# A change to a kernel

A Trainium2 kernel in raw Bass. Each change is traced through the code before it is run; then its result is given, and at the end why.

## The inputs

From the reference program:

~~~python
kernel_name = 'mk_xattn_ffn_d2_seqx_r4_321b9f'
~~~

The reference program's inputs, by name, type and shape:

~~~text
x: float32 [4, 512, 512]
ctx_2048: float32 [4, 64, 512]
mask_BxS2_bk0: bool [4, 64]
L0_ffn_ln1_w: float32 [512]
L0_ffn_ln2_w: float32 [512]
L0_ffn_kv_d_w: float32 [512, 128]
L0_ffn_q_d_w: float32 [512, 128]
L0_ffn_k_u_w: float32 [128, 256]
L0_ffn_v_u_w: float32 [128, 512]
L0_ffn_q_u_w: float32 [128, 256]
L0_ffn_rope_k_w: float32 [512, 256]
L0_ffn_rope_q_w: float32 [128, 256]
L0_ffn_o_w: float32 [512, 512]
L0_ffn_sh_gate: float32 [512, 256]
L0_ffn_sh_up: float32 [512, 256]
L0_ffn_sh_down: float32 [256, 512]
L0_ffn_r_gate: float32 [7, 512, 256]
L0_ffn_r_up: float32 [7, 512, 256]
L0_ffn_r_down: float32 [7, 256, 512]
L0_ffn_router_w: float32 [512, 7]
L0_ffn_router_b: float32 [7]
L1_ffn_router_w: float32 [32, 512]
L1_ffn_w_gate: float32 [32, 512, 192]
L1_ffn_w_up: float32 [32, 512, 192]
L1_ffn_w_down: float32 [32, 192, 512]
~~~

## The kernel

This version passes the check below. Parts that the changes do not touch are left out, as marked.

~~~python
import math
from contextlib import ExitStack
import concourse.bass as bass
from concourse import mybir
F32, F32R, BF16, I32, U32, U8 = mybir.dt.float32, mybir.dt.float32r, mybir.dt.bfloat16, mybir.dt.int32, mybir.dt.uint32, mybir.dt.uint8
ALU, ACT, AX = mybir.AluOpType, mybir.ActivationFunctionType, mybir.AxisListType
P = 128
BATCH, SEQ, D = 4, 512, 512
TOKENS = BATCH * SEQ
TILES = TOKENS // P
TPB = SEQ // P
DC = D // P
KEYS = 64
HEADS, HD = 16, 32
ROT = HD // 2
LAT = 128
EPS = 1e-5
BLOCKS = TOKENS // P
RING = 4
GROUP = 8
SPLITS = 4
RESULTS = 4
# ... lines 23 to 42 left out
class Moe:
    def __init__(self, name, experts, routed, top, inner, scaling):
# ... lines 45 to 48 left out
        most = (TOKENS * top) // P + routed
# ... lines 50 to 54 left out
        self.loads = 16 * (2 + len(self.fc) + (self.tail > 0))
        self.up = 2 * inner
        self.cols = DC * self.up + len(self.fc) * D
        self.runs = self.first == 0
        self.entry = 1 if self.runs else 2
        self.width = D + (routed if self.runs else 0)
        self.slots = self.blocks * P
        self.spare = 2 * P if self.runs else P
# ... lines 63 to 74 left out
    def run(self, ins):
        self.did(ins)
        self.wait()
def hold(eng, sem, count, passed):
    eng.wait_ge(sem, count)
    eng.sem_inc(passed, 1)
def since(eng, sem, count):
    if not isinstance(count, int) or count > 0:
        eng.wait_ge(sem, count)
def tile_at(a, i):
    return a[:, bass.ds(i, 1), :].rearrange("p a n -> p (a n)")
def build(nc, a, out, stop=None, debug=None):
    ctx = ExitStack()
    def sb(name, shape, dt=F32):
        return ctx.enter_context(nc.sbuf_tensor(name, shape, dt))
    def sem(name):
        return ctx.enter_context(nc.semaphore(name))
    with ctx:
        m = {
# ... lines 94 to 96 left out
            "psum": ctx.enter_context(nc.psum_tensor("psum", [P, 8, 512], F32)),
# ... lines 98 to 102 left out
        for moe in (MOE0, MOE1):
            n = moe.name
            dram[n] = {
                "rows": nc.dram_tensor(f"{n}_rows", (TOKENS + moe.spare, moe.width), F32, kind="Internal").ap(),
                "sum": nc.dram_tensor(f"{n}_sum", (TOKENS + moe.spare, D), F32, kind="Internal").ap(),
                "other": nc.dram_tensor(f"{n}_other", (TOKENS + moe.spare, D), F32, kind="Internal").ap(),
                "slots": nc.dram_tensor(f"{n}_slots", (moe.slots + (P * P if moe.runs else 0), moe.entry), F32, kind="Internal").ap(),
            }
        dram["flipped"] = nc.dram_tensor("flipped", (BATCH - 2, P, DC * SEQ), F32, kind="Internal").ap()
        s_init = sem("tables_set")
        m["loaded"] = [sem(f"loaded{u}") for u in range(RING)]
        m["gathered"] = [sem(f"gathered{u}") for u in range(GROUP)]
        m["emptied"] = [sem(f"emptied{u}") for u in range(RESULTS)]
        m["tile_steps"] = {n: sem("tile_" + n) for n in "copied rt rth rts wh wl up silu hidden ht hts res".split()}
# ... lines 117 to 123 left out
        for name, shape, dt in [("shared_up", [P, DC, MOE0.up], F32), ("shared_down", [P, len(MOE0.fc), D], F32)] + \
                [(f"unit{u}", [P, DC * SEQ], F32R) for u in range(4)]:
# ... lines 126 to 137 left out
        m["w_up1"] = sb("moe1_w_up", [P, RING * DC, MOE1.up])
        m["w_down1"] = sb("moe1_w_down", [P, RING * len(MOE1.fc), D])
# ... lines 140 to 145 left out
def dump(nc, debug, d, before, moe):
    with nc.semaphore("dumped") as s, nc.Block(no_gpsimd_drain=True) as block:
# ... lines 148 to 154 left out
def keep_busy(nc, m, c, products, bank, half=False):
    rows = slice(P // 2, P) if half else slice(0, P)
    for _ in range(products):
        nc.tensor.matmul(m["psum"][rows, bank, :], c["ident"][:, rows], m["const"][:, 0:D], start=True, stop=True)
# ... lines 159 to 180 left out
def count(nc, steps, r, moe, c, before, masked):
# ... lines 182 to 201 left out
    nc.tensor.matmul(o, c["earlier"], r["mask"][:, :, :].rearrange("p t e -> p (t e)"), start=True, stop=False)
# ... lines 203 to 233 left out
def cross(nc, a, m, c, dram, s_init, x_first, mv, var, rstd, rms, weights):
    ctx = ExitStack()
    with ctx:
        def sb(name, shape, dt=F32):
            return ctx.enter_context(nc.sbuf_tensor("c_" + name, shape, dt))
        ps, ctx_sb = m["psum"], sb("ctx_sb", [P, BATCH, D])
# ... lines 240 to 253 left out
        S = {n: ctx.enter_context(nc.semaphore("c_" + n)) for n in
             ("const x_q x weights ones_set ctxt ctxts means means_out meaned var_q rstd_q xn xnt xnts s shift e p pt pts o "
              "var zeroed x_done x_saved dve pool").split()}
# ... lines 257 to 261 left out
        def _(sp):
# ... lines 263 to 269 left out
            for b in range(BATCH):
                sp.dma_start(x_of(b, slice(0, TPB - 1)), x_in[:, b, 0:TPB - 1, :]).then_inc(S["x"], 16)
            for dst, src in weights:
                sp.dma_start(dst, src).then_inc(S["weights"], 16)
            for moe in (MOE0, MOE1):
                d = dram[moe.name]
                sp.dma_start(d["slots"][0:moe.slots, :].rearrange("(b p) e -> b (p e)", p=P), a[moe.name + "_empty"]).then_inc(s_init, 16)
                for n in ("rows", "sum", "other"):
                    sp.dma_start(d[n][TOKENS:TOKENS + moe.spare, 0:D], a["zero_rows"][0:moe.spare, :]).then_inc(s_init, 16)
                if moe.runs:
                    sp.dma_start(d["rows"][TOKENS:TOKENS + moe.spare, D:moe.width], a["zero_rows"][:, 0:moe.routed]).then_inc(s_init, 16)
            zeros = a["zero_rows"][0:P, :].rearrange("p d -> (p d)").unsqueeze(0).to_broadcast([TILES, P * D])
            sp.dma_start(dram["moe1"]["other"][0:TOKENS, :].rearrange("(n p) d -> n (p d)", p=P), zeros).then_inc(s_init, 16)
            to = lambda b: dram["moe0"]["sum"][b * SEQ:(b + 1) * SEQ, :].rearrange("(t p) d -> p t d", p=P)
            for b in range(1, BATCH):
                sp.wait_ge(S["meaned"], (b + 1) * (TPB - 1))
                sp.dma_start(to(b)[:, 0:TPB - 1, :], x_of(b, slice(0, TPB - 1))).then_inc(S["x_saved"], 16)
# ... lines 287 to 293 left out
        def _(pool):
# ... lines 295 to 313 left out
            own.run(two_norms(g, own, m, var, mv, rstd, rms, slice(0, TPB)))
# ... lines 315 to 331 left out
        def _(dve):
            v = nc.vector
            own = Steps(dve, S["dve"], 0, m["passed"]["dve"])
            def stats_of(src, t, to):
                own.did(v.bn_stats(stats[:, t, :], src))
# ... lines 337 to 342 left out
            for b in range(BATCH):
                dve.wait_ge(S["ctxt"], b + 1)
                for g in range(GH):
                    rows = slice(g * HD, (g + 1) * HD)
# ... lines 347 to 356 left out
            for half in range(2):
                rows = slice(half * KEYS, (half + 1) * KEYS)
# ... lines 359 to 433 left out
SHARED_NAMES = "stash back whi wlo rhi rlo up silu product hid_hi hid_lo down res stored".split()
# ... lines 435 to 442 left out
def shared_products(nc, m, hi, lo, c, half, bank):
    cols = slice(half * MOE0.inner + c * P, half * MOE0.inner + (c + 1) * P)
    o, mm = m["psum"][:, bank, :], nc.tensor.matmul
    for k in range(DC):
        w_hi, w_lo = (w[:, cols] for w in shared_weight(m, k, False))
        mm(o, w_hi, hi[k], start=(k == 0), stop=False)
        mm(o, w_hi, lo[k], start=False, stop=False)
        last = mm(o, w_lo, hi[k], start=False, stop=(k == DC - 1))
    return last
def shared_result(nc, m, hid_hi, hid_lo, c, t, bank):
    rows, o, mm = slice(t * P, (t + 1) * P), m["psum"][:, bank, :], nc.tensor.matmul
# ... lines 454 to 457 left out
def front(nc, a, m, c, dram, s_init):
    ctx = ExitStack()
    with ctx:
        def sb(name, shape, dt=F32):
            return ctx.enter_context(nc.sbuf_tensor(name, shape, dt))
        def sem(name):
            return ctx.enter_context(nc.semaphore(name))
        ps, x = m["psum"], sb("x_sb", [P, TPB, D])
# ... lines 466 to 488 left out
        HALF = SEQ // 2
        q_hi, q_lo, k_hi, k_lo = (unit(m, u) for u in range(4))
        begin = nc.sbuf_base
        q_st, k_st = sb("q_st", [P, HEADS, HALF], F32R), sb("k_st", [P, HEADS, SEQ], F32R)
# ... lines 493 to 499 left out
        z_t = sb("z_t", [P, DC, SEQ])
# ... lines 501 to 503 left out
        kv_d, q_d = sb("kv_d", [LAT, SEQ]), sb("q_d", [LAT, SEQ])
# ... lines 505 to 508 left out
        prob = sb("prob", [P, 2, 2, SEQ])
# ... lines 510 to 513 left out
        hn_t = sb("hn_t", [P, DC, SEQ])
        last_t = nc.alloc_sbuf_tensor_at("last_t", [P, DC, SEQ], F32, offset=m["unit3_at"])
# ... lines 516 to 522 left out
        S = {n: sem("f_" + n) for n in names}
        light_in, heavy_in = [sem(f"f_light{k}") for k in range(DC)], [sem(f"f_heavy{k}") for k in range(DC)]
        m["spare_front"] = [s for n, s in S.items() if n != "scattered"]
        sh = m["shared"] = {n: m["early"].enter_context(nc.semaphore("sh_" + n, num=m["spare_cross"].pop().num)) for n in SHARED_NAMES}
        over = lambda name, shape, dt, at: nc.alloc_sbuf_tensor_at("o_" + name, shape, dt, offset=at)
        chunks = lambda t: [t[:, k, :] for k in range(t.shape[1])]
        SIZE = 4 * DC * SEQ
        saved = (v_sbs[0][:, :, :], qk[:, :, :, :].rearrange("p u h e -> p (u h e)").rearrange("p (c q) -> p c q", c=DC))
        raw = [chunks(t) for t in (*saved, hn_t, last_t)]
        lo = [chunks(over(f"lo{n}", [P, DC, SEQ], F32R, at)) for n, at in enumerate((v_at, qk_at, hn_t_at))] + [chunks(unit(m, 3))]
        hi = [chunks(over("hi0", [P, DC, SEQ], F32R, down_at)), chunks(k_st[:, 0:DC, :]), chunks(k_st[:, DC:2 * DC, :]),
              chunks(over("hi3", [P, DC, SEQ], F32R, m["shared_up_at"]))]
        m["last_rows"] = hi[BATCH - 1], lo[BATCH - 1]
        gate = chunks(over("gate", [P, 2, SEQ], F32, begin))
        hid, hid_lo = (chunks(over(name, [P, 2, SEQ], dt, begin + SIZE // 2)) for name, dt in (("hid", F32), ("hid_lo", F32R)))
        hid_hi = chunks(over("hid_hi", [P, 2, SEQ], F32R, begin + SIZE))
        k_at = begin + 2 * SIZE
        res = [over("res0", [P, TPB, D], F32, k_at + 2 * SIZE), prob[:, :, :, :].rearrange("p u e k -> p (u e) k"),
# ... lines 541 to 570 left out
        def bank_of(n, e):
            b, s = divmod(n, NS)
            return (b % 2, 2, 1 - b % 2)[(2 * (s - PHASE) + e) % 3] if is_wide(n) else (b + s) % 2
        def score_at(n, e, cols):
            at = 0 if is_wide(n) else e * HALF
            return ps[:, bank_of(n, e), at:at + cols]
# ... lines 577 to 580 left out
        def _(sp):
            to = lambda table, b: table[b * SEQ:(b + 1) * SEQ, :].rearrange("(t p) d -> p t d", p=P)
            def stack(k, half, landed):
                cols = slice(half * HALF, (half + 1) * HALF)
                heads, of_group = slice(k * GH, (k + 1) * GH), slice(k * HD, (k + 1) * HD)
                for u in range(len(q_parts)):
                    rows = slice(u * HD, (u + 1) * HD)
# ... lines 588 to 598 left out
            for b in range(BATCH):
# ... lines 600 to 603 left out
                if b == LAST:
# ... lines 605 to 607 left out
                    load_expert(sp, a, MOE0, 0, 0, m["shared_up"], m["shared_down"], m["loaded"])
# ... lines 609 to 640 left out
            def shared_out(n):
                sp.wait_ge(sh["res"], TPB * (n + 1))
                sp.dma_start(to(r0["other"], n), res[n][:, :, :]).then_inc(sh["stored"], 16)
            sp.wait_ge(S["hn"], TPB * BATCH)
            sp.dma_start(to(r0["rows"], LAST), hn(LAST)[:, :, :]).then_inc(S["rows_out"], 16)
            shared_out(0)
            sp.wait_ge(S["acc"], TPB * BATCH)
            sp.dma_start(to(r0["sum"], LAST), x[:, :, :]).then_inc(S["rows_out"], 16)
            shared_out(1)
            shared_out(2)
            sp.wait_ge(S["rows_out"], 32 * BATCH)
            sp.wait_ge(sh["stored"], 16 * LAST)
        @block.gpsimd
        def _(pool):
# ... lines 655 to 658 left out
            pool.sem_inc(S["sent"], 1)
            own = Steps(pool, S["scales"], 1)
            two_norms(g, own, m, var, mv, rstd, rms, slice(TPB, TILES)).then_inc(S["scales"], 1)
# ... lines 662 to 669 left out
            def slots_sent(b):
                pool.wait_ge(S["scattered"], 16 * SCATTERS * (b + 1))
                pool.sem_inc(S["sent"], 1)
# ... lines 673 to 687 left out
        def _(act):
# ... lines 689 to 738 left out
            def weight_piece(piece):
                if piece == 0:
                    act.wait_ge(m["loaded"][0], MOE0.loads)
# ... lines 742 to 753 left out
            def silu(n, j):
                act.wait_ge(sh["up"], 2 * n + j + 1)
# ... lines 756 to 759 left out
            def shared_out(n):
                for t in range(TPB):
                    act.wait_ge(sh["down"], n * TPB + t + 1)
                    sc.activation(res[n][:, t, :], ps[:, SHARED_BANKS[t // 2][t % 2], :], ACT.Copy, scale=1.0 / MOE0.scaling).then_inc(sh["res"], 1)
# ... lines 764 to 838 left out
            shared_out(0)
# ... lines 840 to 850 left out
            shared_out(1)
# ... lines 852 to 854 left out
            shared_out(2)
        @block.vector
        def _(dve):
# ... lines 858 to 893 left out
            def normed(b, t):
# ... lines 895 to 900 left out
                src = z if b > 0 else x
                own.run(v.tensor_scalar(z[:, t, :], src[:, t, :], mv[:, n, 0:1], rstd[:, n:n + 1], ALU.subtract, ALU.mult))
                v.scalar_tensor_tensor(z[:, t, :], z[:, t, :], rms[:, n:n + 1], ln1[:, :], ALU.mult, ALU.mult).then_inc(S["z"], 1)
            def queries_rest(b, t):
                dve.wait_ge(S["qts"], b * TPB + t + 1)
                at = slice(t * P, (t + 1) * P)
                v.scalar_tensor_tensor(q_lo[:, :, at], ps[:, BANK["tq"][t], :].rearrange("p (c q) -> p c q", q=P), HD ** -0.5,
                                       q_hi[:, :, at].bitcast(F32), ALU.mult, ALU.subtract).then_inc(S["qls"], 1)
            def keys_rest(b, t):
                dve.wait_ge(S["kts"], b * TPB + t + 1)
                at = slice(t * P, (t + 1) * P)
                v.tensor_tensor(k_lo[:, :, at], ps[:, BANK["tk"][t], :].rearrange("p (c q) -> p c q", q=P),
                                k_hi[:, :, at].bitcast(F32), ALU.subtract).then_inc(S["kls"], 1)
            def rotate(b, t):
                i = t % 2
                dve.wait_ge(S["pr"], b * TPB + t + 1)
                src = ps[:, 3, :].rearrange("p (h e) -> p h e", e=ROT)
                cos = c["cos"][:, t * ROT:(t + 1) * ROT].unsqueeze(1).to_broadcast([P, 2 * HEADS, ROT])
                sin = c["sin"][:, t * ROT // 2:(t + 1) * ROT // 2].unsqueeze(1).to_broadcast([P, 2 * HEADS, ROT // 2])
                own.did(v.tensor_tensor(rot_a[:, :, :], src, cos, ALU.mult))
                own.did(v.tensor_tensor(rot_b[:, :, 0:ROT // 2], src[:, :, ROT // 2:ROT], sin, ALU.mult))
                own.did(v.tensor_tensor(rot_b[:, :, ROT // 2:ROT], src[:, :, 0:ROT // 2], sin, ALU.mult))
# ... lines 923 to 970 left out
            def route(b, part):
# ... lines 972 to 982 left out
                if part == 2:
                    count(nc, own, r, MOE0, c, m["before0"], S["masked"])
# ... lines 985 to 1083 left out
        def _(pe):
# ... lines 1085 to 1091 left out
            def four(bank, src):
                for k in range(DC):
                    last = tr(ps[:, bank, k * P:(k + 1) * P], src[:, k * P:(k + 1) * P], ident)
                return last
            def scores(n, e):
# ... lines 1097 to 1101 left out
                take(bank_of(n, e), "pexp", 2 * n + (e + 1 if is_wide(n) else 2))
                mm(score_at(n, e, cols), q_st[:, 2 * hp + e, at:at + P], k_st[:, 2 * hp + e, 0:cols], start=True, stop=False)
                mm(score_at(n, e, cols)[:, cols - P:cols], ident16[:, :], future16[:, :], start=False, stop=True).then_inc(S["st"], 1)
            def attend(n):
# ... lines 1106 to 1113 left out
                for j in range(STEPS[s][0] + 1):
                    for at in (s, s + 1):
                        i, hp = STEPS[at]
                        for e in range(2):
                            k, g = divmod(2 * hp + e, GH)
                            cols = slice((2 * hp + e) * HD, (2 * hp + e + 1) * HD)
# ... lines 1120 to 1152 left out
            def plain(b, t):
                q, bank = slice(t * P, (t + 1) * P), BANK["pp"][t]
# ... lines 1155 to 1159 left out
            def turned(b, t):
                q = slice(t * P, (t + 1) * P)
# ... lines 1162 to 1200 left out
            def shared_ups(n, j):
# ... lines 1202 to 1206 left out
                else:
                    pe.wait_ge(sh["res"], TPB * (n - 1) + 2 * (j + 1))
                for half in range(2):
                    last = shared_products(nc, m, hi[n], lo[n], j, half, SHARED_BANKS[j][half])
                last.then_inc(sh["up"], 1)
# ... lines 1212 to 1321 left out
def load_expert(sp, a, moe, e, u, w_up, w_down, loaded):
    n_fc, I = len(moe.fc), moe.inner
    up = w_up[:, u * DC:(u + 1) * DC, :]
# ... lines 1325 to 1332 left out
    sp.dma_start(up[:, :, 0:I], gate_w.rearrange("(c p) n -> p c n", p=P)).then_inc(loaded[u], 16)
    sp.dma_start(up[:, :, I:2 * I], up_w.rearrange("(c p) n -> p c n", p=P)).then_inc(loaded[u], 16)
    for j, (f, w) in enumerate(moe.fc):
        sp.dma_start(w_down[0:w, u * n_fc + j, :], down_w[f:f + w, :]).then_inc(loaded[u], 16)
    if moe.tail:
        sp.dma_start(w_down[w:2 * w, u * n_fc + j, :], down_w[f:f + w, :]).then_inc(loaded[u], 16)
def mixture(nc, a, m, c, d, moe, before):
    ctx = ExitStack()
    with ctx:
        def sb(name, shape, dt=F32):
            return ctx.enter_context(nc.sbuf_tensor(f"{moe.name}_{name}", shape, dt))
        def sem(name):
            return ctx.enter_context(nc.semaphore(f"{moe.name}_{name}"))
        ps = m["psum"]
        E, N, G, I = moe.experts, moe.tiles, moe.groups, moe.inner
        full, n_fc = E * BLOCKS, len(moe.fc)
        ident = c["ident"]
        if moe.runs:
            w_up, w_down = m["w_up1"], m["w_down1"]
        else:
            w_up, w_down = sb("w_up", [P, RING * DC, moe.up]), sb("w_down", [P, RING * n_fc, D])
# ... lines 1354 to 1363 left out
        if not moe.runs:
# ... lines 1365 to 1368 left out
        own = SPLITS if moe.runs else SPLITS - 2
        w_hi = [sb(f"w_hi{u}", [P, DC * 2 * I], F32R) for u in range(own)]
        w_lo = [sb(f"w_lo{u}", [P, DC * 2 * I], F32R) for u in range(own)]
        if not moe.runs:
# ... lines 1373 to 1387 left out
        res = [sb(f"res{u}", [P, D]) for u in range(RESULTS)]
        loaded, gathered = m["loaded"], m["gathered"]
        loaded_0 = 0 if moe is MOE0 else MOE0.loads * (MOE0.experts // RING)
        gathered_0 = 0 if moe is MOE0 else 16 * (MOE0.tiles // GROUP)
        S = {n: sem(n) for n in ("counted chain tiled flipped listed ready down").split()}
# ... lines 1393 to 1396 left out
        bank_of = (lambda n: (1 + n, 0)) if moe.runs else (lambda n: (7, n * P))
        if not moe.runs:
            sh, (last_hi, last_lo) = m["shared"], m["last_rows"]
            over = lambda name, at: [nc.alloc_sbuf_tensor_at(f"moe0_{name}{j}", [P, SEQ], F32, offset=at + 4 * D * j)[:, :] for j in range(2)]
            s_gate, s_hid = over("s_gate", part_at + 4 * D * 4), over("s_hid", part_at + 4 * D * (GROUP + 4))
            s_hid_lo, s_hid_hi = [part_lo[4 + j][:, :] for j in range(2)], [part_hi[6 + j][:, :] for j in range(2)]
            ALL_UPS, ALL_DOWNS = 2 * BATCH, TPB * BATCH
        sums = (d["sum"], d["other"])
# ... lines 1405 to 1407 left out
        def tiles_done(eng, name, count):
            if not isinstance(count, int) or count > 0:
                eng.wait_ge(T[name], tiles_0 + count)
# ... lines 1411 to 1419 left out
        def _(sp):
            def load(e, u):
                load_expert(sp, a, moe, e, u, w_up, w_down, loaded)
            if moe.runs:
                for u in range(RING):
                    sp.wait_ge(loaded[u], loaded_0 + moe.loads)
                    sp.sem_inc(S["ready"], 1)
                sp.wait_ge(S["tiled"], 1)
                with sp.Fori(1, E // RING) as g:
                    for u in range(RING):
                        free = sp.value_load(starts_i[0:1, bass.ds(g * RING + u - RING + 1, 1)], min_val=1, max_val=N)
                        hold(sp, S["down"], free, m["passed"]["sp"])
                        load(g * RING + u, u)
# ... lines 1433 to 1455 stand in the diff
            table_rows = d["slots"][0:moe.slots, :].rearrange("(b p) e -> b (p e)", p=P)
            if moe.runs:
                write_runs(pool, m, BATCH - 1, m["run_ids"][:, :], d["slots"], None)
                pool.wait_ge(m["listed1"], 16 * TPB * BATCH)
            else:
                for used in m["spare_front"]:
                    pool.sem_clear(used)
            def tables():
                pool.wait_ge(S["tiled"], 2)
                for j in range(G):
                    pool.indirect_dma_start(table[:, j, :], None, table_rows, bass.IndirectOffsetOnAxis(block[:, j:j + 1], 0)).then_inc(landed[j], 16)
            def gather(t):
                u = t % GROUP
                tiles_done(pool, "res" if moe.runs else "rt", t - GROUP + 1)
                if t % P == 0:
                    pool.wait_ge(S["listed"], t // P + 2)
                pool.indirect_dma_start(rows[u][:, :], None, d["rows"], bass.IndirectOffsetOnAxis(ids[:, t:t + 1], 0)).then_inc(gathered[u], 16)
            def emptied_of(t):
                pool.wait_ge(emptied[t % RESULTS], emptied_0 + 16 * (t // RESULTS + 1))
            def add(t):
                tiles_done(pool, "res", t + 1)
                if not moe.runs and t == 1:
                    pool.wait_ge(sh["stored"], 16 * (BATCH - 1 + TPB))
                if t >= 2:
                    emptied_of(t - 2)
                pool.indirect_dma_start(sums[t % 2], bass.IndirectOffsetOnAxis(ids[:, t:t + 1], 0), res[t % RESULTS][:, :], None,
# ... lines 1482 to 1492 left out
        def _(act):
            sc = nc.scalar
            def flip(t, u):
                i = u % 2
                tiles_done(act, "rt", t + 1)
                tiles_done(act, "up", t - 1)
                sc.activation(rows_hi[i][:, :], ps[:, i, :], ACT.Copy).then_inc(T["rth"], 1)
            def expert_of(t):
                if isinstance(t, int) and t < KNOWN:
                    return KNOWN_EXPERT, KNOWN_EXPERT + 1
                if isinstance(t, int) and t == KNOWN:
                    act.wait_ge(S["listed"], 1)
                needed = act.value_load(of_tile[0:1, 1, bass.ds(t, 1)], min_val=1, max_val=E)
                return (needed - 1) % RING, needed
            def split(t, u, at, needed):
                act.wait_ge(S["ready"], needed)
                tiles_done(act, "up", t - SPLITS + 1)
                act.sem_inc(m["passed"]["act"], 1)
# ... lines 1511 to 1522 left out
            def tail_of_weights(t, u, at, needed):
                act.wait_ge(S["ready"], needed)
                since(act, S["down"], t - GROUP + 1)
                act.sem_inc(m["passed"]["act"], 1)
                sc.activation(tail_hi[u % GROUP][:, :], tile_at(w_down, at * n_fc + n_fc - 1), ACT.Copy).then_inc(tail_made["hi"], 1)
            def silu(t, u):
                i = u % 2
                tiles_done(act, "up", t + 1)
                tiles_done(act, "hidden", t - 1)
                sc.activation(gate[i][:, :], ps[:, 2 + i, 0:I], ACT.Silu).then_inc(T["silu"], 1)
            def result(g, u):
                i, t = u % 2, g * GROUP + u
                if moe.runs:
# ... lines 1536 to 1539 left out
                if moe.runs:
                    of_row = rows[u][:, bass.ds(expert, 1)]
                else:
                    if isinstance(t, int) and t == 0:
                        act.wait_ge(S["listed"], G + 1)
                        act.wait_ge(sh["stored"], 16 * (BATCH - 1 + TPB))
                    of_row = weight[:, bass.ds(t, 1)]
                sc.activation(res[u % RESULTS][:, :], ps[:, 5 + i, :], ACT.Copy, scale=of_row).then_inc(T["res"], 1)
# ... lines 1548 to 1570 left out
            def shared_silu(j):
                act.wait_ge(sh["up"], ALL_UPS - 1 + j)
# ... lines 1573 to 1576 left out
            def shared_out(t):
                act.wait_ge(sh["down"], ALL_DOWNS - TPB + t + 1)
                sc.activation(res[t][:, :], ps[:, LAST_BANKS[t // 2][t % 2], :], ACT.Copy, scale=1.0 / moe.scaling).then_inc(sh["res"], 1)
            if not moe.runs:
                for j in range(2):
                    shared_silu(j)
                    shared_hidden_hi(j)
            for t in range(SPLITS):
                at, needed = expert_of(t)
                if moe.tail:
                    tail_of_weights(t, t, at, needed)
# ... lines 1588 to 1598 stand in the diff
        def _(dve):
            v = nc.vector
            own = Steps(dve, S["chain"])
            dve.wait_ge(S["counted"], 1)
            if moe.first:
                own.did(v.memset(tiles_of[:, 0:moe.first], 0.0))
            own.run(v.tensor_scalar(count_i[:, 0:moe.routed], ps[:, 7, 0:moe.routed], float(P - 1), None, ALU.add))
            own.run(v.tensor_scalar(count_i[:, 0:moe.routed], count_i[:, 0:moe.routed], P.bit_length() - 1, None, ALU.logical_shift_right))
            own.run(v.tensor_scalar(tiles_of[:, moe.first:E], count_i[:, 0:moe.routed], 1.0, None, ALU.max))
            own.run(v.tensor_tensor_scan(ends[:, :], m["ones"][:, 0:E], tiles_of[:, :], 0.0, ALU.mult, ALU.add))
# ... lines 1609 to 1614 left out
                own.run(v.tensor_reduce(first[:, j:j + 1], at_or_before[:, j, :], AX.X, ALU.max))
                own.did(v.tensor_tensor(valid[:, j:j + 1], t, ends[:, E - 1:E], ALU.is_lt))
                own.run(v.tensor_tensor(first[:, j:j + 1], t, first[:, j:j + 1], ALU.subtract))
                own.run(v.scalar_tensor_tensor(block_f[:, j:j + 1], begun[:, j:j + 1], float(BLOCKS), first[:, j:j + 1], ALU.mult, ALU.add))
                own.run(v.scalar_tensor_tensor(block_f[:, j:j + 1], block_f[:, j:j + 1], -float(BLOCKS + full), valid[:, j:j + 1], ALU.add, ALU.mult))
            own.did(v.tensor_scalar(pair_i[:, :], begun[:, :], -1.0, None, ALU.add))
            v.tensor_scalar(block[:, :], block_f[:, :], float(full), None, ALU.add).then_inc(S["tiled"], 1)
            own.wait()
            own.run(v.tensor_scalar(pair_i[:, :], pair_i[:, :], RING - 1, None, ALU.bitwise_and))
            own.did(v.tensor_copy(pair[:, :, 0], pair_i[:, :]))
            v.tensor_copy(pair[:, :, 1], begun[:, :]).then_inc(S["tiled"], 1)
            def tiles_listed():
                dve.wait_ge(S["flipped"], 1)
                k, n = (5, 0) if moe.runs else bank_of(2)
                v.tensor_copy(of_tile[:, :, :].rearrange("p a t -> p (a t)"), ps[0:1, k, n:n + 2 * G * P]).then_inc(S["listed"], 1)
                dve.wait_ge(S["listed"], 1)
            def rows_listed():
                for j in range(G):
                    dve.wait_ge(S["flipped"], j + 2)
                    (k, n), (kw, nw) = bank_of(2 * j), bank_of(2 * j + 1)
                    if not moe.runs:
                        own.run(v.tensor_scalar(weight[:, j * P:(j + 1) * P], ps[:, kw, nw:nw + P], 1.0 / moe.scaling, None, ALU.mult))
                    v.tensor_copy(ids[:, j * P:(j + 1) * P], ps[:, k, n:n + P]).then_inc(S["listed"], 1)
                dve.wait_ge(S["listed"], G + 1)
            def shared_product(j):
                dve.wait_ge(sh["silu"], ALL_UPS - 1 + j)
                v.tensor_tensor(s_hid[j], s_gate[j], ps[:, LAST_BANKS[j][1], :], ALU.mult).then_inc(sh["product"], 1)
# ... lines 1642 to 1657 left out
            def rows_rest(t, u):
                i = u % 2
                tiles_done(dve, "rth", t + 1)
                tiles_done(dve, "up", t - 1)
                v.tensor_tensor(rows_lo[i][:, :], ps[:, i, :], rows_hi[i][:, :].bitcast(F32), ALU.subtract).then_inc(T["rts"], 1)
            def split_rest(t, u, at):
                tiles_done(dve, "wh", t + 1)
                tiles_done(dve, "up", t - SPLITS + 1)
                dve.sem_inc(m["passed"]["dve"], 1)
                v.tensor_tensor(w_lo[u % SPLITS][:, :], up_of(at),
                                w_hi[u % SPLITS][:, :].bitcast(F32), ALU.subtract).then_inc(T["wl"], 1)
            def part_rest(t, u, at):
                tiles_done(dve, "wh", t + 1)
                since(dve, S["down"], t - GROUP + 1)
                dve.sem_inc(m["passed"]["dve"], 1)
                v.tensor_tensor(part_lo[u % GROUP][:, :], tile_at(w_down, at * n_fc + n_fc - 1),
                                part_hi[u % GROUP][:, :].bitcast(F32), ALU.subtract)
            def tail_rest(t, u, at):
                dve.wait_ge(tail_made["hi"], t + 1)
                since(dve, S["down"], t - GROUP + 1)
                dve.sem_inc(m["passed"]["dve"], 1)
# ... lines 1679 to 1701 left out
            def place_of(t):
                if isinstance(t, int) and t < KNOWN:
                    return KNOWN_EXPERT
                return dve.value_load(of_tile[0:1, 0, bass.ds(t, 1)], min_val=0, max_val=RING - 1)
            if not moe.runs:
# ... lines 1707 to 1712 left out
            for t in range(3):
# ... lines 1714 to 1719 left out
                if moe.runs and t == 0:
                    tiles_listed()
                    rows_listed()
                if t < 2:
                    rows_rest(t, t)
            product(0, 0)
            groups(dve, tiles)
        @block_.tensor
        def _(pe):
            mm, tr = nc.tensor.matmul, nc.tensor.transpose
            mm(ps[:, 7, 0:moe.routed], m["ones"][:, :], before[:, TPB, :], start=True, stop=True).then_inc(S["counted"], 1)
            def tiles_listed():
                pe.wait_ge(S["tiled"], 3)
                k, n = (5, 0) if moe.runs else bank_of(2)
                for e in range(2):
                    for j in range(G):
# ... lines 1736 to 1742 stand in the diff
                    for e in range(moe.entry):
                        k, n = bank_of(2 * j + e)
                        last = tr(ps[:, k, n:n + P], table[:, j, :].rearrange("p (s e) -> p e s", e=moe.entry)[:, e, :], ident)
                    last.then_inc(S["flipped"], 1)
            def flip(g, u):
                i, t = u % 2, g * GROUP + u
                pe.wait_ge(gathered[u], gathered_0 + 16 * (g + 1))
                tiles_done(pe, "rts", t - 1)
                for k in range(DC):
                    last = tr(ps[:, i, k * P:(k + 1) * P], rows[u][:, k * P:(k + 1) * P], ident)
                last.then_inc(T["rt"], 1)
            def place_of(t):
                if isinstance(t, int) and t == KNOWN - 1:
                    pe.wait_ge(S["listed"], 1)
                if isinstance(t, int) and t < KNOWN:
                    return KNOWN_EXPERT
                return pe.value_load(of_tile[0:1, 0, bass.ds(t, 1)], min_val=0, max_val=RING - 1)
            def up(g, u):
# ... lines 1761 to 1764 left out
                for k in range(DC):
                    rows_k, w_k = slice(k * P, (k + 1) * P), slice(k * 2 * I, (k + 1) * 2 * I)
# ... lines 1767 to 1771 left out
                last.then_inc(T["up"], 1)
            def down(t, u, at):
                i, u = u % 2, u % GROUP
                tiles_done(pe, "hts", t + 1)
                tiles_done(pe, "res", t - 1)
# ... lines 1777 to 1795 left out
            def tiles(g, last):
                started = isinstance(g, int) and g == 0
                at = None if started else place_of(g * GROUP - 1)
                for u in range(GROUP):
# ... lines 1800 to 1803 left out
                    if not last or u < GROUP - 1:
                        up(g + more, over)
                    hidden_flip(t, u)
                    if not started or u > 0:
                        down(t - 1, u - 1, at)
                    at = place_of(t)
                if last:
                    down(N - 1, GROUP - 1, at)
            if moe.runs:
                tiles_listed()
                rows_listed()
                keep_busy(nc, m, c, 2, 6)
                flip(0, 0)
                flip(0, 1)
# ... lines 1818 to 1825 stand in the diff
                rows_listed()
                pe.wait_ge(sh["product"], ALL_UPS)
                for t in range(2, TPB):
                    shared_result(nc, m, s_hid_hi, s_hid_lo, 0, t, banks[1][t - 2])
                pe.wait_ge(sh["hid_lo"], ALL_UPS)
# ... lines 1831 to 1839 stand in the diff
ROUNDS = P // 8
def middle(nc, a, m, c, dram):
    ctx = ExitStack()
    with ctx:
        def sb(name, shape, dt=F32):
            return ctx.enter_context(nc.sbuf_tensor("m_" + name, shape, dt))
        def sem(name):
            return ctx.enter_context(nc.semaphore("m_" + name, num=spare.pop().num if spare else None))
        ps, x = m["psum"], sb("x_sb", [P, TILES, D])
        ctx_sb, ctx_t = sb("ctx_sb", [KEYS, BATCH, D]), sb("ctx_t", [P, BATCH, DC, KEYS])
# ... lines 1850 to 1859 left out
        xn, xn_t = sb("xn", [P, TPB, D]), sb("xn_t", [P, DC, SEQ])
# ... lines 1861 to 1868 left out
        consts = sb("runs", [P, RUNS_COLS])
        c1 = {n: consts[:, u:v] for n, (u, v) in RUNS.items()}
        base, left, picks = sb("base", [P, 1]), sb("left", [P, P]), sb("picks", [P, 2, P])
        found, empty = sb("found", [P, P]), sb("empty", [P, P])
        run_ids = [sb(f"run_ids{u}", [P, P]) for u in range(BATCH - 1)] + [m["run_ids"]]
        names = ("w mask ctx ct cts xn ft fe s shift e p pt pts o x3 hn logit lsh le masked ranked "
                 "slotted rows_out own var rstd var2 rstd2 shared runs shift1 shift2").split()
        S = {n: sem(n) for n in names}
# ... lines 1877 to 1882 left out
        def _(sp):
            def tables(at, n, arrived):
                for to, table in ((x, r0["sum"]), (x_other, r0["other"])):
                    sp.dma_start(to[:, at:at + n, :], table[at * P:(at + n) * P, :].rearrange("(t p) d -> p t d", p=P)).then_inc(arrived, 16)
# ... lines 1887 to 1892 left out
            sp.dma_start(consts[:, :], a["runs"]).then_inc(S["runs"], 16)
            tables(tile(2, 0), TPB, x_in[3])
            tables(tile(3, 0), TPB, x_in[4])
            for b in range(BATCH):
                of_batch = slice(tile(b, 0), tile(b + 1, 0))
                to = lambda table: table[b * SEQ:(b + 1) * SEQ, :].rearrange("(t p) d -> p t d", p=P)
# ... lines 1899 to 1904 left out
                if b < 2:
                    for u in (2 * b, 2 * b + 1):
                        load_expert(sp, a, MOE1, u, u, m["w_up1"], m["w_down1"], m["loaded"])
            sp.wait_ge(S["rows_out"], 48 * BATCH)
        @block.gpsimd
        def _(pool):
            g = nc.gpsimd
            def first_norm(b):
                at = slice(tile(b, 0), tile(b + 1, 0))
# ... lines 1914 to 1927 left out
        def _(act):
# ... lines 1929 to 1964 left out
            for b in range(BATCH):
                ahead = b + 1 < BATCH
                if ahead:
# ... lines 1968 to 1970 left out
                if ahead:
# ... lines 1972 to 1974 left out
                if ahead:
# ... lines 1976 to 1979 left out
        def _(dve):
            v = nc.vector
            own = Steps(dve, S["own"])
# ... lines 1983 to 1991 left out
            def statistics(b):
# ... lines 1993 to 1998 left out
                of_batch = slice(tile(b, 0), tile(b + 1, 0))
# ... lines 2000 to 2005 left out
            def shift_of(b):
                of_batch = slice(tile(b, 0), tile(b + 1, 0))
# ... lines 2008 to 2042 left out
            def choose_experts(b):
# ... lines 2044 to 2048 left out
                for t in range(TPB):
                    own.did(v.match_replace(rest[:, t, :], r["value"][:, t, :], r["prob"][:, t, :], -1.0))
# ... lines 2051 to 2060 left out
                own.run(v.tensor_tensor(share[:, b, :, :], r["prob"][:, :, :], r["mask"][:, :, :], ALU.mult))
                v.tensor_tensor(share[:, b, :, :], share[:, b, :, :], r["total"][:, :, :].to_broadcast([P, TPB, N]), ALU.mult).then_inc(S["shared"], 1)
            def run_starts(b):
                before = m["before1"]
                if b == 0:
                    dve.wait_ge(S["runs"], 16)
                dve.wait_ge(S["ranked"], b + 1)
                own.did(v.tensor_copy(base[:, :], ps[:, 3, P:P + 1]))
                own.did(v.tensor_copy(before[:, 0, :], before[:, TPB, :]))
                own.wait()
# ... lines 2071 to 2081 stand in the diff
                own.did(v.scalar_tensor_tensor(empty[:, :], of_batch, 0.0, c1["spare"], ALU.is_equal, ALU.mult))
                own.wait()
                own.run(v.scalar_tensor_tensor(found[:, :], of_batch, 0.0, found[:, :], ALU.is_gt, ALU.mult))
                v.tensor_tensor(run_ids[b][:, :], found[:, :], empty[:, :], ALU.add).then_inc(S["slotted"], 1)
            add_tables(0)
            statistics(0)
            normed(0)
            dve.wait_ge(S["mask"], 16)
            own.run(v.tensor_copy(mask[:, :, :], mask_u8[:, :, :]))
# ... lines 2091 to 2100 left out
            for b in range(BATCH):
                ahead = b + 1 < BATCH
# ... lines 2103 to 2110 left out
                if ahead:
# ... lines 2112 to 2121 left out
                if ahead:
# ... lines 2123 to 2125 left out
                if ahead:
# ... lines 2127 to 2131 left out
        def _(pe):
            mm, tr = nc.tensor.matmul, nc.tensor.transpose
            ident = c["ident"]
            def flip(n, src):
                since(pe, S["fe"], n - 1)
                for k in range(DC):
                    last = tr(ps[:, n % 2, k * P:(k + 1) * P], src[:, k * P:(k + 1) * P], ident)
# ... lines 2139 to 2178 left out
            def run_keys(b):
                pe.wait_ge(S["masked"], b + 1)
                if b == 0:
                    pe.wait_ge(S["runs"], 16)
# ... lines 2183 to 2202 left out
def finish(nc, m, d, out):
    parts, each = 4, TILES // 4
    ctx = ExitStack()
    with ctx:
        one = ctx.enter_context(nc.sbuf_tensor("e_one", [P, TILES, D], F32))
        two = ctx.enter_context(nc.sbuf_tensor("e_two", [P, TILES, D], F32))
        loaded = m["loaded"]
        loaded_0 = MOE0.loads * (MOE0.experts // RING) + MOE1.loads * (MOE1.experts // RING)
        summed, stored = ctx.enter_context(nc.semaphore("e_summed")), ctx.enter_context(nc.semaphore("e_stored"))
# ... lines 2212 to 2214 left out
        def _(sp):
            for u in range(parts):
                at = slice(u * each, (u + 1) * each)
                sp.dma_start(one[:, at, :], by_row(d["sum"][0:TOKENS, :])[:, at, :]).then_inc(loaded[u], 16)
                sp.dma_start(two[:, at, :], by_row(d["other"][0:TOKENS, :])[:, at, :]).then_inc(loaded[u], 16)
            for u in range(parts):
                at = slice(u * each, (u + 1) * each)
                sp.wait_ge(summed, u + 1)
                sp.dma_start(by_row(out.rearrange("b s d -> (b s) d"))[:, at, :], one[:, at, :]).then_inc(stored, 16)
            sp.wait_ge(stored, 16 * parts)
        @block.vector
        def _(dve):
            for u in range(parts):
                at = slice(u * each, (u + 1) * each)
                dve.wait_ge(loaded[u], loaded_0 + 32)
# ... lines 2230 to 2234 left out
def constants():
# ... lines 2236 to 2238 left out
    angle = np.outer(np.arange(SEQ, dtype=f), (1.0 / 10000.0 ** (np.arange(0, ROT, 2, dtype=f) / f(ROT))).astype(f)).astype(f)
    cos, sin = np.cos(angle).astype(f), np.sin(angle).astype(f)
    by_tile = lambda t: t.reshape(TPB, P, -1).transpose(1, 0, 2).reshape(P, -1)
    seen = np.arange(KEYS)[None, :] <= np.arange(SEQ - P, SEQ)[:, None] + KEYS - SEQ
    parts = {
# ... lines 2244 to 2247 left out
        "offset0": np.tile((np.arange(8) + MOE0.first) * TOKENS, (P, 1)),
# ... lines 2249 to 2251 left out
    for moe in (MOE0, MOE1):
        empty = np.zeros((moe.blocks, P, moe.entry), f)
        empty[:, :, 0] = TOKENS + moe.spare - P + np.arange(P)
        for e in range(moe.first):
            part = empty[e * BLOCKS:(e + 1) * BLOCKS]
            part[:, :, 0] = np.arange(TOKENS).reshape(BLOCKS, P)
# ... lines 2258 to 2261 left out
    runs = {
        "key": np.diag(P - np.arange(P)), "spare": np.tile(TOKENS + np.arange(P), (P, 1)), "owner": owner,
        "start": np.where(owner, row % n * TOKENS, MOE1.slots + P * row),
        "after": (row // n + 1) * P + SEQ * np.arange(BATCH)[None, :],
    }
    out["runs"] = np.concatenate([np.asarray(runs[k], f) for k in RUNS], 1)
    return out
def kernel(**inputs):
# ... lines 2270 to 2280 left out
    out = nc.dram_tensor("out", (BATCH, SEQ, D), F32, kind="ExternalOutput").ap()
# ... lines 2282 to 2284 left out
~~~

## The check

Each version is built for the chip and then run in the instruction-level simulator with its race detector on. The run must end, and the outputs must be finite and agree with the reference within bounds. A version can fail by a data race, a semaphore race, a deadlock, NaN or inf, wrong values, a read of memory that it has not written, or a refusal by the build. The simulator fills memory that was never written with NaN and refuses most reads of bytes that still belong to an earlier tile.

## Change 1, to the kernel above

~~~diff
--- before.py
+++ after.py
@@ -1433,23 +1433,28 @@
                         sp.wait_ge(loaded[u], loaded_0 + moe.loads * (g + 1))
                         sp.sem_inc(S["ready"], 1)
                 return
-            for e in range(1, RING + 1):
+            def arrived(e, count):
+                sp.wait_ge(loaded[e % RING], count * moe.loads)
+                sp.sem_inc(S["ready"], 1)
+            load(1, 1)
+            sp.sem_inc(S["ready"], 1)
+            arrived(1, 1)
+            sp.wait_ge(gathered[0], 16)
+            load(2, 2)
+            sp.wait_ge(sh["res"], ALL_DOWNS)
+            for t in range(TPB):
+                sp.dma_start(d["other"][TOKENS - SEQ + t * P:TOKENS - SEQ + (t + 1) * P, :], res[t][:, :]).then_inc(sh["stored"], 16)
+            arrived(2, 1)
+            for e in (3, 4):
                 load(e, e % RING)
-            sp.sem_inc(S["ready"], 1)
-            for e in range(1, RING + 1):
-                if e == RING - 1:
-                    sp.wait_ge(sh["res"], ALL_DOWNS)
-                    for t in range(TPB):
-                        sp.dma_start(d["other"][TOKENS - SEQ + t * P:TOKENS - SEQ + (t + 1) * P, :], res[t][:, :]).then_inc(sh["stored"], 16)
-                sp.wait_ge(loaded[e % RING], moe.loads * (1 if e < RING else 2))
-                sp.sem_inc(S["ready"], 1)
+            arrived(3, 1)
+            arrived(4, 2)
             sp.wait_ge(S["tiled"], 1)
             for e in range(RING + 1, E):
                 free = sp.value_load(starts_i[0:1, e - RING + 1:e - RING + 2], min_val=1, max_val=N)
                 hold(sp, S["down"], free, m["passed"]["sp"])
                 load(e, e % RING)
-                sp.wait_ge(loaded[e % RING], 2 * moe.loads)
-                sp.sem_inc(S["ready"], 1)
+                arrived(e, 2)
         @block_.gpsimd
         def _(pool):
             g = nc.gpsimd
@@ -1588,11 +1593,14 @@
                 if not moe.runs and t == 2:
                     act.wait_ge(sh["down"], ALL_DOWNS)
                 split(t, t, at, needed)
-                if not moe.runs and t < 2:
-                    shared_out(2 * t)
-                    shared_out(2 * t + 1)
+                if not moe.runs and t == 0:
+                    shared_out(0)
+                    shared_out(1)
                 if t < 2:
                     flip(t, t)
+                if not moe.runs and t == 1:
+                    shared_out(2)
+                    shared_out(3)
             silu(0, 0)
             groups(act, tiles)
         @block_.vector
@@ -1625,7 +1633,7 @@
             v.tensor_copy(pair[:, :, 1], begun[:, :]).then_inc(S["tiled"], 1)
             def tiles_listed():
                 dve.wait_ge(S["flipped"], 1)
-                k, n = (5, 0) if moe.runs else bank_of(2)
+                k, n = (5, 0) if moe.runs else (6, 0)
                 v.tensor_copy(of_tile[:, :, :].rearrange("p a t -> p (a t)"), ps[0:1, k, n:n + 2 * G * P]).then_inc(S["listed"], 1)
                 dve.wait_ge(S["listed"], 1)
             def rows_listed():
@@ -1730,13 +1738,12 @@
             mm(ps[:, 7, 0:moe.routed], m["ones"][:, :], before[:, TPB, :], start=True, stop=True).then_inc(S["counted"], 1)
             def tiles_listed():
                 pe.wait_ge(S["tiled"], 3)
-                k, n = (5, 0) if moe.runs else bank_of(2)
+                k, n = (5, 0) if moe.runs else (6, 0)
                 for e in range(2):
                     for j in range(G):
                         at = n + (e * G + j) * P
                         last = mm(ps[0:1, k, at:at + P], pair[:, j, e:e + 1], ident, start=True, stop=True)
                 last.then_inc(S["flipped"], 1)
-                pe.wait_ge(S["listed"], 1)
             def rows_listed():
                 for j in range(G):
                     pe.wait_ge(landed[j], 16)
@@ -1818,8 +1825,8 @@
             else:
                 banks = LAST_BANKS
                 shared_products(nc, m, last_hi, last_lo, 1, 0, banks[1][0])
+                shared_products(nc, m, last_hi, last_lo, 1, 1, banks[1][1]).then_inc(sh["up"], 1)
                 tiles_listed()
-                shared_products(nc, m, last_hi, last_lo, 1, 1, banks[1][1]).then_inc(sh["up"], 1)
                 pe.wait_ge(sh["hid_lo"], ALL_UPS - 1)
                 for t in range(2):
                     shared_result(nc, m, s_hid_hi, s_hid_lo, 0, t, banks[0][t])
@@ -1831,9 +1838,11 @@
                 for t in range(TPB):
                     shared_result(nc, m, s_hid_hi, s_hid_lo, 1, t, banks[t // 2][t % 2]).then_inc(sh["down"], 1)
                 flip(0, 0)
-                pe.wait_ge(sh["res"], ALL_DOWNS)
+                pe.wait_ge(sh["res"], ALL_DOWNS - 2)
                 flip(0, 1)
             up(0, 0)
+            if not moe.runs:
+                pe.wait_ge(sh["res"], ALL_DOWNS)
             groups(pe, tiles)
 FLIPS = {what: TPB * n for n, what in enumerate(
     [("x", 0)] + [what for b in range(BATCH - 1) for what in (("x", b + 1), ("h", b))] + [("h", BATCH - 1)])}
@@ -2071,11 +2080,13 @@
                 own.did(v.scalar_tensor_tensor(m["run_at"][:, b, :], c1["owner"], base[:, 0:1], c1["start"], ALU.mult, ALU.add))
             def pick(b, rounds):
                 for n in rounds:
-                    eight = picks[:, b % 2, 8 * n:8 * n + 8]
-                    src = ps[:, 3, 0:P] if n == 0 else left[:, :]
+                    of_round = slice(8 * n, 8 * n + 8)
+                    ahead = slice(8 * n, P)
+                    eight = picks[:, b % 2, of_round]
+                    src = ps[:, 3, 0:P] if n == 0 else left[:, ahead]
                     own.run(v.max(eight, src))
                     if n < ROUNDS - 1:
-                        own.run(v.match_replace(left[:, :], eight, src, 0.0))
+                        own.run(v.match_replace(left[:, ahead], eight, src, 0.0))
             def list_runs(b):
                 of_batch = picks[:, b % 2, :]
                 own.did(v.tensor_scalar(found[:, :], of_batch, -1.0, c1["after"][:, b:b + 1], ALU.mult, ALU.add))
~~~

### Trace

1. The hunks in order.
- SP, MOE0 only: loads of experts 1 to 4 are staggered. A new wait on `gathered[0]` appears, and `sh["res"]` is now waited on before expert 2's `ready`. Slots 1, 2, 3, 0 of `w_up`/`w_down`.
- ACT, MOE0: `shared_out(2)` and `shared_out(3)` move behind `flip(1, 1)`; both pairs stay inside trips 0 and 1.
- DVE and PE `tiles_listed`, MOE0: bank 7 columns 256 onward become bank 6 columns 0 onward.
- PE `tiles_listed`, both mixtures: `pe.wait_ge(S["listed"], 1)` is removed.
- PE, MOE0: the second shared product moves before `tiles_listed`. `flip(0, 1)` waits for `ALL_DOWNS - 2`, and the full wait follows `up(0, 0)`.
- DVE `pick` in `middle`: the scanned window shrinks by 8 columns each round.

2. Counts of `loaded` and `ready`. Expert 0 was loaded in `front` into `shared_up` and `shared_down`, giving `loaded[0] = L`. `load(4, 0)` makes it 2L, so `arrived(4, 2)` fits. `arrived(1, 1)`, `arrived(2, 1)` and `arrived(3, 1)` have L each. Later experts ask for 2L, as the replaced loop did. `ready` goes 1 (bare increment), 2, 3, 4, 5, then one per expert. The index meaning is unchanged.

3. Can `sp.wait_ge(gathered[0], 16)` hang? `gather(0)` waits for `listed` 2. That is DVE's two increments, fed by PE's `tiles_listed` and `rows_listed`, which need `tiled` and `landed`. Pool's table DMAs need `tiled` 2. None of these printed lines waits for expert 2, or for the stores SP issues afterwards. Could another increment meet the wait? The next one on this semaphore is `gather(8)`, which waits for `rt` 1. PE signals `rt` 1 only after its own wait for 16 there. The first 16 is therefore always `gather(0)`'s, and the full increment is what the Trainium skill's DMA page demands.

4. Is there a cycle between `ready`, `sh["res"]` and ACT? SP now gives `ready` 3 only after `sh["res"]` reaches `ALL_DOWNS`, which needs `shared_out(3)`. ACT trip 0: `needed` is `KNOWN_EXPERT + 1` while t < `KNOWN`, then `split(0)`, outs 0 and 1, `flip(0, 0)`. Trip 1: `expert_of(1)`, `split(1)`, `flip(1, 1)`, then outs 2 and 3. If tile 1 belongs to expert 2, `needed` is 3 and `split(1)` waits for `ready` 3. SP would hold that back for an output ACT has not made. The replaced loop gave `ready` 3 before the `res` wait, so it had no such case.

5. When can tile 1 be expert 2's? Tile counts are `max(ceil(count / 128), 1)`, so only if the first routed expert has at most 128 tokens in 2048 and `KNOWN` is 1. The offset table and `loads` arithmetic point to about eight experts. An even split of 2048 × top routed pairs over eight gives at least 256 each, hence two or more tiles. The values of `KNOWN` and `top` are left out. On near-balanced drawn inputs `needed` is 2 at trip 1, and `arrived(1, 1)` meets it. The cycle depends on data and is a residual risk.

6. ACT against PE. At t = 0 ACT waits for `down` counts. PE gives all four before `flip(0, 0)`. Outs 0 and 1 raise `res` to `ALL_DOWNS - 2`, PE then runs `flip(0, 1)`, `rt` becomes 2, ACT's `flip(1, 1)` passes, and outs 2 and 3 follow. PE's final wait comes after `up(0, 0)`, whose weights and rows come from trip 0. ACT does not need `up` before outs 2 and 3: `tiles_done(act, "up", t - 1)` with t = 1 is 0. The chain closes.

7. Banks around the relaxed wait. `flip(0, 0)` writes bank 0, `flip(0, 1)` bank 1, and `up(0, 0)` the bank `silu` reads, 2. While `up(0, 0)` runs, ACT may still read `LAST_BANKS[1]` for outs 2 and 3. The Trainium skill's PSUM page makes same bank and quadrant access by two engines an error. Neither `LAST_BANKS` nor the body of `up` is printed. The wait for `ALL_DOWNS - 2` covers `LAST_BANKS[0]`. If `LAST_BANKS[1]` held bank 2 this would be a race, but no printed line says so. After the full wait come `up(0, 1)` in bank 3 and the later stages.

8. Bank 6 for the listing. PE writes row 0 at columns 0 to 2·G·P. The old place started at column 256 of a 512-column bank, so G is 1 and the new range is 0:256, which fits. The next MOE0 writer of bank 6, by `ps[:, 5 + i]`, is `down` of tile 1. It needs DVE work queued behind `tiles_listed`, and DVE itself waits for `listed`. Whether bank 6 is among the shared banks is again `LAST_BANKS`, unseen. `rows_listed` uses bank 7 columns 0:256, whose last reader is DVE's count before `tiled`.

9. Removed PE wait, as protection of `of_tile`. In MOE0 `place_of` waits at `KNOWN - 1`. If `KNOWN` is 0 in MOE1, no printed wait in `place_of` fires. PE however passes `gathered[0]` in `flip(0, 0)` first. That follows `gather(0)`, which follows `listed` 2, and DVE's in-order queue puts the `of_tile` copy's increment at 1. The read is ordered. As protection of PSUM in MOE1: the listing is in bank 5, row transposes go to banks 1 and 3 for G = 2, `keep_busy` to bank 6, and `down(0)` to bank 5 after DVE's later product. Closed.

10. Moved second product. It writes `banks[1][1]` and signals `up` before `tiles_listed`. Its inputs are `last_hi` and `last_lo`. PE needs only `tiled` 3 from DVE at the listing, which DVE reaches without the shared products. No cycle.

11. Does the shrinking window in `pick` lose keys? The key matrix is `diag(P - arange(P))`, so against a 0/1 mask column p should hold P - p or 0, decreasing from left to right. Round 0 takes the first eight chosen columns. Any surviving nonzero key then has at least eight chosen columns before it, so it sits at column 8 or later. After n rounds survivors sit at 8n or later, and columns below hold zeros. For n = 1 the source is `left[:, 8:128]`, for n = 7 `left[:, 56:128]`, and for n = 15 `left[:, 120:128]`, exactly eight values for `max`. Round 0 writes all 128 columns of `left`. Round 14 rewrites 112:128, covering round 15's read. With fewer survivors `max` yields zeros and replacing zero by zero changes nothing. Picks are identical, and `own.run` still separates the steps.

12. Result buffers. SP stores `res[t]` after all four outputs. ACT's `result` at t = 0 and Pool's `add` at t = 1 both still wait for `16 * (BATCH - 1 + TPB)` of `stored`. ACT's wait for `down` at t = 2 still precedes the later splits.

13. Weighing. The printed lines show no certain fault. The data-dependent cycle of step 4 needs a lightly loaded first expert. The riskiest new access is `up(0, 0)` beside outs 2 and 3: the partial wait closes it for the first bank pair, and the second pair rests on an unprinted table. The forecast is that the version passes.

Verdict before the run: it passes the check (chance of passing: 75 in 100).

### Result

The version passed the check. It also gave the right result on a Trainium2 chip.

## Why change 1 passed

A near version failed with a data race:

~~~text
PsumBankConflict: PSUM bank conflict (core 0): PE WRITE(psum) and the earlier DVE READ(psum) both use PSUM bank 7, partitions 0-31, and nothing orders them: the earlier instruction is DVE instruction #961 and engine PE is only synchronized with DVE instructions through #960.
Prior Instruction I-10173 : DVE TensorCopy wait:S[moe0_flipped]>=1 out=[dt.int32@moe0_of_tile_set:[[256, 1], [1, 256]]] in=[dt.float32@psum_set+3840:[[4096, 1], [1, 256]]]  update:S[moe0_listed]++1
[cut]
~~~

From that version to this one:

~~~diff
--- before.py
+++ after.py
@@ -1634,5 +1634,5 @@
             def tiles_listed():
                 dve.wait_ge(S["flipped"], 1)
-                k, n = (5, 0) if moe.runs else bank_of(2)
+                k, n = (5, 0) if moe.runs else (6, 0)
                 v.tensor_copy(of_tile[:, :, :].rearrange("p a t -> p (a t)"), ps[0:1, k, n:n + 2 * G * P]).then_inc(S["listed"], 1)
                 dve.wait_ge(S["listed"], 1)
@@ -1739,5 +1739,5 @@
             def tiles_listed():
                 pe.wait_ge(S["tiled"], 3)
-                k, n = (5, 0) if moe.runs else bank_of(2)
+                k, n = (5, 0) if moe.runs else (6, 0)
                 for e in range(2):
                     for j in range(G):
~~~

The easiest place to break was the removed `pe.wait_ge(S["listed"], 1)` in PE's `tiles_listed`. In MOE0, `rows_listed` goes on to transpose table rows into `bank_of(0)` and `bank_of(1)`: bank 7, columns 0 to 255. The near version kept the listing in `bank_of(2)`, bank 7 from column 256, where the message's offset 3840 = 7 × 512 + 256 falls. DVE #961, the `of_tile` copy, could still be reading there. PE was ordered only through #960: with the wait removed, no printed line between the listing and those transposes requires `listed`; the wait in `place_of` comes later. The message names the DVE read and a PE write; the transposes of `rows_listed` are the likely writer, as the PE instruction is cut off.

Here `k, n = (5, 0) if moe.runs else (6, 0)` on both engines puts the listing in bank 6. The bank 7 transposes then share no bank with that copy. DVE's earlier bank 7 read, the count, is ordered before them by `pe.wait_ge(S["tiled"], 3)`.

The deciding rule comes from the message and the Trainium skill's PSUM page: the unit is the bank within a quadrant, so disjoint columns give no protection. Which line orders bank 6's next writer rests partly on `LAST_BANKS` and on left-out lines.

The trace in hindsight. The forecast was right. Step 8 came closest: it puts the listing in bank 6 and closes `rows_listed` in bank 7 through the count. It did not link the bank move to the removed wait, and step 9 treated that wait's PSUM protection only for MOE1. Recounted: G is 1 in MOE0 (256 = 2·G·P), survivors after n rounds sit at 8n or later, and `ready` reaches 3 only after `sh["res"]`. The pass settles, for this input, that steps 4 and 5's cycle is not met; a lightly loaded first expert is not run. In the simulator it also settles step 7's doubt about outs 2 and 3 beside `up(0, 0)`. Steps 5, 7 and 8 rested on the left-out `KNOWN`, `LAST_BANKS` and `up`.

To carry over. When a wait between a PSUM reader and the next PE write is removed, list the banks and quadrants of the PE writes that follow it and require a different bank or quadrant from the pending read, or another ordering wait; different columns of the same bank and quadrant are not enough.
